# A change to a kernel

A Trainium2 kernel in raw Bass. Each change is traced through the code before it is run; then its result is given, and at the end why.

## The inputs

From the reference program:

~~~python
kernel_name = 'mk_dlrm_tower_d1_rec_r8_303dd6'
~~~

The reference program's inputs, by name, type and shape:

~~~text
dense_ctx: float32 [1024, 16]
ids: int32 [1024, 32]
tbl_0: float32 [12500, 64]
tbl_1: float32 [125000, 64]
tbl_2: float32 [1000, 64]
tbl_3: float32 [12500, 64]
tbl_4: float32 [12500, 64]
tbl_5: float32 [125000, 64]
tbl_6: float32 [12500, 64]
tbl_7: float32 [125000, 64]
tbl_8: float32 [1000, 64]
tbl_9: float32 [1000, 64]
tbl_10: float32 [1000, 64]
tbl_11: float32 [1000, 64]
tbl_12: float32 [1250, 64]
tbl_13: float32 [1000, 64]
tbl_14: float32 [1250, 64]
tbl_15: float32 [12500, 64]
tbl_16: float32 [1250, 64]
tbl_17: float32 [1000, 64]
tbl_18: float32 [12500, 64]
tbl_19: float32 [1250, 64]
tbl_20: float32 [12500, 64]
tbl_21: float32 [12500, 64]
tbl_22: float32 [1250, 64]
tbl_23: float32 [1000, 64]
tbl_24: float32 [1250, 64]
tbl_25: float32 [1250, 64]
tbl_26: float32 [1000, 64]
tbl_27: float32 [1000, 64]
tbl_28: float32 [1000, 64]
tbl_29: float32 [1000, 64]
tbl_30: float32 [1000, 64]
tbl_31: float32 [1000, 64]
W_top1: float32 [512, 512]
b_top1: float32 [512]
W_top2: float32 [512, 256]
b_top2: float32 [256]
W_top3: float32 [256, 1]
L0_rec_kernel: float32 [64, 496, 64]
~~~

## The kernel

This version passes the check below.

~~~python
from contextlib import ExitStack
from dataclasses import dataclass
import numpy as np
import concourse.bass as bass
from concourse import mybir
F32 = mybir.dt.float32
I32 = mybir.dt.int32
ALU = mybir.AluOpType
ACT = mybir.ActivationFunctionType
AX_X = mybir.AxisListType.X
P = 128
FIELDS = 32
EMBED = 64
BATCH = 1024
DENSE = 16
HID1, HID2 = 512, 256
TILES = BATCH // P
PAIRS = FIELDS * (FIELDS - 1) // 2
HALVES = 2
SLOTS = 8
BANK = SLOTS * EMBED
GROUPS = 4
GROUP = FIELDS // GROUPS
GROUP_PAIRS = GROUP // 2
@dataclass(frozen=True)
class Work:
    lower: tuple
    upper: tuple
    products: tuple
    slots: int = SLOTS
    def pieces(self):
        both = [(0, *p) for p in self.lower], [(1, *p) for p in self.upper]
        return [p for k in range(2) for side in both for p in side[k:k + 1]]
def full(m, c):
    return Work(((m, 0, SLOTS),), ((m, 0, SLOTS),), ((0, SLOTS, SLOTS * c, SLOTS * c),))
def own_first(g):
    m, f = GROUP_PAIRS * g, GROUP * g
    return Work(((m + 1, 0, 3), (m + 2, 3, 4)), ((m + 1, 0, 2), (m + 2, 2, 5)),
                ((0, 2, f, f), (2, 1, f + 3, f + 4), (3, 4, f, f)), 7)
def own_last(g):
    m, f = GROUP_PAIRS * g, GROUP * g
    return Work(((m, 0, 1), (m + 3, 1, 6)), ((m + 3, 0, 7),), ((0, 1, f + 1, f + 6), (1, 6, f, f)), 7)
def plan_blocks():
    def fulls(m):
        return [full(m, c) for c in range(m // GROUP_PAIRS)]
    blocks = [
        own_first(0), own_last(0), *fulls(4), *fulls(5), *fulls(6), own_first(1), *fulls(7), own_last(1),
        *fulls(8), *fulls(9), *fulls(10), own_first(2), *fulls(11), own_last(2),
        *fulls(12), *fulls(13), *fulls(14), own_first(3), *fulls(15)[:2], own_last(3), *fulls(15)[2:]]
    order = "SSTTTSSSTSTTTSST" "TSTTSTSSSTTSSTST"
    plan = list(zip(blocks, [kind == "T" for kind in order], strict=True))
    assert all(len(b.products) == 1 for b, turned in plan if turned)
    return plan
PLAN = plan_blocks()
BLOCKS = [b for b, _ in PLAN]
TURNED = [t for _, t in PLAN]
NB = len(BLOCKS)
NT = sum(TURNED)
NS = NB - NT
K_AT = [EMBED * sum(b.slots for b in BLOCKS[:n]) for n in range(NB + 1)]
T_INDEX = [sum(TURNED[:n]) for n in range(NB)]
S_INDEX = [n - T_INDEX[n] for n in range(NB)]
STRAIGHT_AT = [n for n in range(NB) if not TURNED[n]]
TURNED_AT = [n for n in range(NB) if TURNED[n]]
FIRST_PARTS = [(0, 4), (4, 6), (6, 8), (8, 10), (10, 12), (12, 14), (14, 16)]
SECOND_PARTS = [(0, 4), (4, 8), (8, 12), (12, 16)]
PARTS = [(0, 8), (8, 12), (12, 16)]
def parts_of(t):
    return (FIRST_PARTS, SECOND_PARTS)[t] if t < 2 else PARTS
def part_of(parts, n):
    return next(p for p, (_, stop) in enumerate(parts) if max(piece[0] for piece in BLOCKS[n].lower) < stop)
LOW = SLOTS // 2
ON_DVE = 4
USLOTS = 3
SRING = 8
H0S = 3
YS = 2
TRING = 13
EMBS = 2
GATHER_AT = [
    ("u", 9), ("u", 10), ("u", 12), ("mlp", 2), ("u", 13), ("u", 14), ("u", 15), ("u", 17), ("u", 18), ("mlp", 4),
    ("u", 19), ("u", 21), ("u", 22), ("done", 21), ("done", 22), ("u", 24), ("u", 26), ("done", 25), ("done", 26),
    ("u", 28), ("u", 29), ("u", 31), ("done", 30)]
OWN_GATHER_AT = [
    ("u", 0), ("u", 1), ("u", 3), ("done", 2), ("u", 4), ("u", 5), ("u", 6), ("u", 8), ("mlp", 0)]
FIRST_GATHERS = {10: ("turn", 0), 12: ("u", 0), 14: ("u", 1), 16: ("turn", 1), 18: ("u", 2), 20: ("u", 3),
                 21: ("turn", 2), 22: ("u", 4), 23: ("u", 5), 24: ("u", 6), 25: ("turn", 3), 26: ("u", 7),
                 27: ("u", 8), 28: ("u", 9), 29: ("turn", 4), 30: ("u", 10), 31: ("u", 11)}
SECOND_GATHERS = [
    ("u", 12), ("u", 13), ("u", 14), ("u", 15), ("turn", 5), ("u", 16), ("u", 17), ("u", 18), ("u", 19), ("u", 20),
    ("turn", 6), ("u", 21), ("u", 22), ("u", 23), ("u", 24), ("u", 25), ("u", 26), ("u", 27), ("turn", 0),
    ("u", 28), ("u", 29), ("u", 30), ("u", 31)]
assert len(GATHER_AT) + len(OWN_GATHER_AT) == FIELDS and len(SECOND_GATHERS) == len(GATHER_AT)
def gather_step(t, f):
    early = f < len(GATHER_AT)
    tile, step = (t - 1, GATHER_AT[f]) if early else (t, OWN_GATHER_AT[f - len(GATHER_AT)])
    return tile, step
def places(n):
    b = BLOCKS[n]
    found = []
    for half, side in enumerate((b.lower, b.upper)):
        with_k = {at + d: 2 * m + half for m, at, w in side for d in range(w)}
        other = {p[0] + d: p[2 + half] + d for p in b.products for d in range(p[1])}
        found += [(half * SLOTS + s, with_k[s], other[s]) for s in range(b.slots)]
    return found
def act_slots(n):
    return [s for s, _, _ in places(n)][:HALVES * BLOCKS[n].slots - ON_DVE]
ACT_COLUMN = [sum(len(act_slots(k)) for k in range(n) if not TURNED[k]) for n in range(NB)]
ON_ACT = sum(len(act_slots(n)) for n in range(NB) if not TURNED[n])
STRAIGHT = ON_ACT + NS * ON_DVE
S_CHUNKS = (STRAIGHT + DENSE) // P
T_CHUNKS = NT * HALVES * SLOTS // P
DIRECT_FROM = 3
PHASES_AT = {7: 0, 9: 1, 10: 2, 12: 3, 17: 4, 19: 5}
RELU_AT = {0: (10, 0), 1: (17, 0)}
PHASES = len(PHASES_AT)
DIRECT_TO = RELU_AT[1][0] + (RELU_AT[1][1] > 0)
FIRST_DIRECT = ACT_COLUMN[DIRECT_FROM]
STOP_DIRECT = ACT_COLUMN[DIRECT_TO]
LAST_STRAIGHT = max(n for n in range(NB) if not TURNED[n])
LAST_ON_ACT = BLOCKS[LAST_STRAIGHT].slots
LAST_SHARED = ACT_COLUMN[LAST_STRAIGHT] + LAST_ON_ACT
CHUNKS = S_CHUNKS + T_CHUNKS
QUAD = 32
PICK = T_CHUNKS * P
assert (STRAIGHT + DENSE) % P == 0 and (NT * HALVES * SLOTS) % P == 0 and CHUNKS == 4
def sum_place(b, half, d):
    return d % T_CHUNKS, QUAD * (half * HALVES + d // T_CHUNKS), b
def pair_row(i, j):
    i, j = min(i, j), max(i, j)
    return i * (2 * FIELDS - i - 1) // 2 + j - i - 1
def w1_rows():
    rows = [None] * (T_CHUNKS * P)
    for n in range(NB):
        if TURNED[n]:
            for s, j, i in places(n):
                chunk, quad, place = sum_place(T_INDEX[n], s // SLOTS, s % SLOTS // 2)
                rows[chunk * P + quad + 2 * place + s % 2] = pair_row(i, j)
    straight = [n for n in range(NB) if not TURNED[n]]
    rows += [pair_row(i, j) for n in straight for s, i, j in places(n) if s in act_slots(n)]
    rows += [pair_row(i, j) for n in straight for s, i, j in places(n) if s not in act_slots(n)]
    return rows + list(range(PAIRS, PAIRS + DENSE))
K_PER_LOAD = 2
K_WITH_PART = [4, 6, 8, 10, 12, 14, 16]
FIRST_TURN_AT = {0: 0, 2: 1, 4: 2, 7: 3, 10: 4, 16: 5, 21: 6}
EARLY_TURN_AT = 27
FIRST_EARLY_TURN_AT = 28
SECOND_TURN_AT = {0: 1, 5: 2, 12: 3}
TURN_AT = {4: 1, 12: 2}
def own_turns(t):
    return SECOND_TURN_AT if t == 1 else TURN_AT
def early_turn(t, n):
    return t + 1 < TILES and n == (EARLY_TURN_AT if t else FIRST_EARLY_TURN_AT)
def slot_uses():
    uses = []
    for t in range(TILES):
        for n in range(NB):
            if t == 0 and n in FIRST_TURN_AT:
                uses.append(("turn", 0, FIRST_TURN_AT[n]))
            uses.append(("u", t, n))
            if t > 0 and n in own_turns(t):
                uses.append(("turn", t, own_turns(t)[n]))
            if early_turn(t, n):
                uses.append(("turn", t + 1, 0))
    return uses
SLOT_USE = {use: at for at, use in enumerate(slot_uses())}
def used(t, n):
    return SLOT_USE["u", t, n] + 1
def turned(t, n):
    return SLOT_USE["turn", t, part_of(parts_of(t), n)] + 1
assert all(turned(t, n) < used(t, n) for t in range(TILES) for n in range(NB))
PORTIONS = 4
PORTION = NT // PORTIONS
LATE_SPREAD_AT, SUMS_AT, LATE_SUMS_AT, SPREAD_AT = 4, 23, 27, 31
SPREAD_COPY_AT, LOGIT_COPY_AT = (4, 9), (21, 6)
LAST_SPREAD_AT = 29
PICKS_AT = [SUMS_AT, LATE_SUMS_AT, SPREAD_AT, LATE_SPREAD_AT]
STEPS = 3
LOGIT = CHUNKS - 1
def build(nc, ids, tables, k_pairs, dense, w1, b1, w2, b2, w3, ident, pick, out):
    with ExitStack() as ctx:
        def sb(name, shape, dt=F32):
            return ctx.enter_context(nc.sbuf_tensor(name, shape, dt))
        def sem(name):
            return ctx.enter_context(nc.semaphore(name))
        k_sb = sb("k_sb", [P, K_AT[NB]])
        emb = [sb(f"emb{u}", [P, FIELDS * EMBED]) for u in range(EMBS)]
        emb_t = [sb(f"emb_t{u}", [P, FIELDS // 2, P]) for u in range(2)]
        prod_s = sb("prod_s", [P, SRING * HALVES * BANK])
        prod_t = [sb(f"prod_t{s}", [P, HALVES * BANK]) for s in range(TRING)]
        h0 = [sb(f"h0_{t}", [P, STRAIGHT + DENSE]) for t in range(H0S)]
        h0_t = sb("h0_t", [P, CHUNKS, P])
        h1_t = sb("h1_t", [P, 4, P])
        h2_t = sb("h2_t", [P, 2, P])
        y_row = sb("y_row", [1, YS * P])
        w1_sb = sb("w1_sb", [P, 4, HID1])
        w2_sb = sb("w2_sb", [P, 4, HID2])
        w3_sb = sb("w3_sb", [P, 2])
        b1_sb = sb("b1_sb", [P, 4])
        b2_sb = sb("b2_sb", [P, 2])
        id_sb = sb("id_sb", [P, P])
        pick_sb = sb("pick_sb", [P, 62])
        ids_sb = sb("ids_sb", [P, TILES, FIELDS], I32)
        u_ps = [ctx.enter_context(nc.psum_tensor(f"u_ps{s}", [P, HALVES * BANK], F32)) for s in range(USLOTS)]
        side_ps = ctx.enter_context(nc.psum_tensor("side_ps", [P, 4, P], F32))
        acc_ps = ctx.enter_context(nc.psum_tensor("acc_ps", [P, 4, P], F32))
        mlp_ps = [side_ps[:, :2], acc_ps[:, 2:]]
        first_ids_loaded = sem("first_ids_loaded")
        ids_loaded = sem("ids_loaded")
        id_loaded = sem("id_loaded")
        pick_loaded = sem("pick_loaded")
        weights_loaded = sem("weights_loaded")
        dense_loaded = [sem(f"dense_loaded{b}") for b in range(H0S)]
        first_gathered = [sem(f"first_gathered{p}") for p in range(len(FIRST_PARTS))]
        second_gathered = [sem(f"second_gathered{p}") for p in range(len(SECOND_PARTS))]
        gathered = [[sem(f"gathered{b}_{p}") for p in range(len(PARTS))] for b in range(EMBS)]
        k_loaded = [sem(f"k_loaded{c}") for c in range(K_WITH_PART[-1])]
        slot_filled = sem("slot_filled")
        slot_emptied = sem("slot_emptied")
        summed_v = sem("summed_v")
        summed_a = sem("summed_a")
        acc_copied = sem("acc_copied")
        picked = sem("picked")
        side_spread = sem("side_spread")
        mlp_part = sem("mlp_part")
        acc_emptied = sem("acc_emptied")
        logit_mm = sem("logit_mm")
        side_copied = sem("side_copied")
        last_turned = sem("last_turned")
        last_copied = sem("last_copied")
        last_h1_mm = sem("last_h1_mm")
        last_h1_a = sem("last_h1_a")
        last_h1_v = sem("last_h1_v")
        last_h2_mm = sem("last_h2_mm")
        last_h2_a = sem("last_h2_a")
        last_h2_v = sem("last_h2_v")
        y_copied = sem("y_copied")
        stored = [sem(f"stored{b}") for b in range(YS)]
        last = TILES - 1
        h1_ps = [u_ps[SLOT_USE["u", last, n] % USLOTS][:, half * BANK:half * BANK + P]
                 for n in (NB - 3, NB - 2) for half in range(2)]
        h2_ps = [u_ps[SLOT_USE["u", last, NB - 1] % USLOTS][:, half * BANK:half * BANK + P] for half in range(2)]
        spread_ps = acc_ps[:, 4 - S_CHUNKS:]
        acc = acc_ps[:].rearrange("p c b -> p (c b)")
        def buffer(t, n):
            at = (t * NS + S_INDEX[n]) % SRING
            return prod_s[:, at * HALVES * BANK:(at + 1) * HALVES * BANK]
        block = ctx.enter_context(nc.Block())
        @block.gpsimd
        def _(pool):
            pool.wait_ge(first_ids_loaded, 16)
            for t in range(TILES):
                if t == 1:
                    pool.wait_ge(ids_loaded, 16)
                for f in range(FIELDS):
                    part = next(p for p, (_, stop) in enumerate(parts_of(t)) if f < 2 * stop)
                    arrived = (first_gathered, second_gathered)[t][part] if t < 2 else gathered[t % EMBS][part]
                    if t == 0 and f in FIRST_GATHERS or t == 1 and f < len(SECOND_GATHERS):
                        kind, at = SECOND_GATHERS[f] if t else FIRST_GATHERS[f]
                        pool.wait_ge(slot_emptied, SLOT_USE[kind, 0, at] + 1)
                    elif t > 0:
                        tile, (kind, at) = gather_step(t, f)
                        if kind == "u":
                            pool.wait_ge(slot_filled, used(tile, at))
                        elif kind == "done":
                            pool.wait_ge(slot_emptied, used(tile, at))
                        else:
                            pool.wait_ge(mlp_part, (tile - 1) * PHASES + at + 1)
                    nc.gpsimd.indirect_dma_start(
                        emb[t % EMBS][:, f * EMBED:(f + 1) * EMBED], None, tables[f],
                        bass.IndirectOffsetOnAxis(ap=ids_sb[:, t, f:f + 1], axis=0),
                    ).then_inc(arrived, 16)
        @block.sync
        def _(sp):
            by_tile = ids.rearrange("(t p) f -> p t f", p=P)
            sp.dma_start(ids_sb[:, 0], by_tile[:, 0]).then_inc(first_ids_loaded, 16)
            sp.dma_start(id_sb[:], ident).then_inc(id_loaded, 16)
            sp.dma_start(ids_sb[:, 1:], by_tile[:, 1:]).then_inc(ids_loaded, 16)
            c = 0
            for p, stop in enumerate(K_WITH_PART):
                while c < stop:
                    if c == 1 or (c > 1 and c == K_WITH_PART[p - 1]):
                        first, last = FIRST_PARTS[p]
                        sp.wait_ge(first_gathered[p], 16 * 2 * (last - first))
                    cols = slice(K_AT[c * K_PER_LOAD], K_AT[min((c + 1) * K_PER_LOAD, NB)])
                    sp.dma_start(k_sb[:, cols], k_pairs[:, cols]).then_inc(k_loaded[c], 16)
                    c += 1
            sp.dma_start(pick_sb[:], pick).then_inc(pick_loaded, 16)
            def load_dense(t):
                sp.dma_start(h0[t % H0S][:, STRAIGHT:], dense[bass.ts(t, P), :]).then_inc(dense_loaded[t % H0S], 16)
            for t in range(H0S):
                load_dense(t)
            sp.dma_start(w1_sb[:], w1.rearrange("(c p) n -> p c n", p=P)).then_inc(weights_loaded, 16)
            sp.dma_start(w2_sb[:], w2.rearrange("(c p) n -> p c n", p=P)).then_inc(weights_loaded, 16)
            sp.dma_start(w3_sb[:], w3).then_inc(weights_loaded, 16)
            sp.dma_start(b1_sb[:], b1).then_inc(weights_loaded, 16)
            sp.dma_start(b2_sb[:], b2).then_inc(weights_loaded, 16)
            for t in range(TILES):
                sp.wait_ge(y_copied, t + 1)
                sp.dma_start(out[:, bass.ts(t, P)], y_row[:, bass.ts(t % YS, P)]).then_inc(stored[t % YS], 16)
                if t + H0S < TILES:
                    load_dense(t + H0S)
            for b in range(YS):
                sp.wait_ge(stored[b], 16 * (TILES // YS))
        @block.scalar
        def _(act):
            def sum_block(t, n, first, stop):
                act.wait_ge(slot_emptied, used(t, n))
                product = buffer(t, n)
                here = act_slots(n)[:LAST_ON_ACT] if (t, n) == (last, LAST_STRAIGHT) else act_slots(n)
                for at in range(first, min(stop, len(here))):
                    slot = product[:, here[at] * EMBED:(here[at] + 1) * EMBED]
                    column = ACT_COLUMN[n] + at
                    to = h0[t % H0S] if DIRECT_FROM <= n < DIRECT_TO else acc
                    done = nc.scalar.activation(slot, slot, ACT.Copy, accum_out=to[:, column:column + 1])
                    if at == len(here) - 1:
                        done.then_inc(summed_a, 1)
            def empty_acc(t):
                act.wait_ge(summed_a, t * NS + S_INDEX[DIRECT_FROM])
                nc.scalar.activation(h0[t % H0S][:, :FIRST_DIRECT], acc[:, :FIRST_DIRECT], ACT.Copy).then_inc(acc_emptied, 1)
            def copy_acc(t):
                act.wait_ge(summed_a, (t + 1) * NS)
                stop = ON_ACT if t < last else LAST_SHARED
                nc.scalar.activation(h0[t % H0S][:, STOP_DIRECT:stop], acc[:, STOP_DIRECT:stop], ACT.Copy).then_inc(acc_copied, 1)
            def copy_spread(t):
                act.wait_ge(side_spread, t + 1)
                nc.scalar.activation(h0_t[:], side_ps[:], ACT.Copy).then_inc(side_copied, 1)
            def hidden1(t):
                act.wait_ge(mlp_part, PHASES * t + 4)
                for m in range(4):
                    done = nc.scalar.activation(h1_t[:, m], mlp_ps[m // 2][:, m % 2], ACT.Relu, bias=b1_sb[:, m:m + 1])
                done.then_inc(side_copied, 1)
            def hidden2(t):
                act.wait_ge(mlp_part, PHASES * t + 6)
                for m in range(2):
                    done = nc.scalar.activation(h2_t[:, m], mlp_ps[m][:, 0], ACT.Relu, bias=b2_sb[:, m:m + 1])
                done.then_inc(side_copied, 1)
            def copy_logit(t):
                act.wait_ge(logit_mm, t + 1)
                if t + 1 < TILES:
                    act.wait_ge(picked, (t + 1) * PORTIONS + 1)
                if t >= YS:
                    act.wait_ge(stored[t % YS], 16 * (t // YS))
                nc.scalar.activation(y_row[:, bass.ts(t % YS, P)], side_ps[0:1, LOGIT], ACT.Copy).then_inc(y_copied, 1)
            for t in range(TILES):
                if t == 1:
                    act.wait_ge(weights_loaded, 80)
                for n in range(NB):
                    if n == DIRECT_FROM:
                        empty_acc(t)
                    begun = 0
                    for step, (at, sums) in ((copy_logit, LOGIT_COPY_AT), (copy_spread, SPREAD_COPY_AT),
                                             (hidden1, RELU_AT[0]), (hidden2, RELU_AT[1])):
                        if t > 0 and at == n:
                            if not TURNED[n] and sums > begun:
                                sum_block(t, n, begun, sums)
                                begun = sums
                            step(t - 1)
                    if not TURNED[n]:
                        sum_block(t, n, begun, HALVES * SLOTS)
                    if t > 0 and n == 0:
                        copy_acc(t - 1)
            copy_acc(last)
            act.wait_ge(picked, TILES * PORTIONS)
            nc.scalar.activation(h0_t[:, :T_CHUNKS], side_ps[:, :T_CHUNKS], ACT.Copy).then_inc(last_copied, 1)
            act.wait_ge(last_turned, 1)
            nc.scalar.activation(h0_t[:, T_CHUNKS:], spread_ps, ACT.Copy).then_inc(last_copied, 1)
            for m in (0, 2):
                act.wait_ge(last_h1_mm, m + 1)
                nc.scalar.activation(h1_t[:, m], h1_ps[m], ACT.Relu, bias=b1_sb[:, m:m + 1]).then_inc(last_h1_a, 1)
            act.wait_ge(last_h2_mm, 1)
            nc.scalar.activation(h2_t[:, 0], h2_ps[0], ACT.Relu, bias=b2_sb[:, 0:1]).then_inc(last_h2_a, 1)
            copy_logit(last)
        @block.vector
        def _(dve):
            def copy_turned(t, part):
                at = SLOT_USE["turn", t, part]
                dve.wait_ge(slot_filled, at + 1)
                first, last = parts_of(t)[part]
                turned_half = u_ps[at % USLOTS][:].rearrange("p (h m b) -> p m h b", h=HALVES, b=P // 2)
                nc.vector.tensor_copy(emb_t[t % 2][:, first:last, :].rearrange("p m (h b) -> p m h b", h=HALVES),
                                      turned_half[:, :last - first]).then_inc(slot_emptied, 1)
            def multiply(t, n):
                at = SLOT_USE["u", t, n]
                dve.wait_ge(slot_filled, at + 1)
                u = u_ps[at % USLOTS][:].rearrange("p (h x) -> p h x", h=HALVES)
                if TURNED[n]:
                    at = t * NT + T_INDEX[n]
                    (_, _, i0, _), = BLOCKS[n].products
                    low = emb_t[t % 2][:, i0 // 2:i0 // 2 + LOW, :].rearrange("p k b -> p (k b)")
                    done = nc.vector.tensor_tensor(
                        prod_t[at % TRING][:].rearrange("p (h x) -> p h x", h=HALVES), u,
                        low.unsqueeze(1).to_broadcast([P, HALVES, BANK]), ALU.mult)
                else:
                    at = t * NS + S_INDEX[n]
                    if at >= SRING:
                        dve.wait_ge(summed_a, at - SRING + 1)
                    product = buffer(t, n).rearrange("p (h x) -> p h x", h=HALVES)
                    by_field = emb[t % EMBS][:].rearrange("p (f e) -> p f e", e=EMBED)
                    for s, w, lower, upper in BLOCKS[n].products:
                        cols = slice(s * EMBED, (s + w) * EMBED)
                        if lower == upper:
                            low = emb[t % EMBS][:, lower * EMBED:(lower + w) * EMBED]
                            low = low.unsqueeze(1).to_broadcast([P, HALVES, w * EMBED])
                        else:
                            low = by_field[:, lower:upper + 1:upper - lower]
                        done = nc.vector.tensor_tensor(product[:, :, cols], u[:, :, cols], low, ALU.mult)
                done.then_inc(slot_emptied, 1)
            def sum_two(t, k):
                first, second = STRAIGHT_AT[k], STRAIGHT_AT[k + 1]
                dve.wait_ge(slot_emptied, used(t, second))
                if (t, second) == (last, LAST_STRAIGHT):
                    upper = buffer(t, second)[:, BANK:BANK + (ON_ACT - LAST_SHARED) * EMBED]
                    nc.vector.tensor_reduce(h0[t % H0S][:, LAST_SHARED:ON_ACT],
                                            upper.rearrange("p (n e) -> p n e", e=EMBED), AX_X, ALU.add)
                step = HALVES * BANK + (BLOCKS[second].slots - BLOCKS[first].slots) * EMBED
                start = (t * NS + k) % SRING * HALVES * BANK + (SLOTS + BLOCKS[first].slots - ON_DVE) * EMBED
                column = ON_ACT + k * ON_DVE
                nc.vector.tensor_reduce(h0[t % H0S][:, column:column + 2 * ON_DVE].rearrange("p (k n) -> p k n", k=2),
                                        two_runs(start, step), AX_X, ALU.add).then_inc(summed_v, 1)
            def two_runs(start, step):
                both = prod_s[:, start:start + 2 * step] if start + 2 * step <= SRING * HALVES * BANK else None
                if both is None:
                    both = prod_s[:, start + ON_DVE * EMBED - step:start + ON_DVE * EMBED + step]
                    return both.rearrange("p (k x) -> p k x", k=2)[:, :, step - ON_DVE * EMBED:].rearrange(
                        "p k (n e) -> p k n e", e=EMBED)
                return both.rearrange("p (k x) -> p k x", k=2)[:, :, :ON_DVE * EMBED].rearrange(
                    "p k (n e) -> p k n e", e=EMBED)
            for t in range(TILES):
                for n in range(NB):
                    if t == 0 and n in FIRST_TURN_AT:
                        copy_turned(0, FIRST_TURN_AT[n])
                    multiply(t, n)
                    if t > 0 and n in own_turns(t):
                        copy_turned(t, own_turns(t)[n])
                    if early_turn(t, n):
                        copy_turned(t + 1, 0)
                    if n > 0 and not TURNED[n - 1] and S_INDEX[n - 1] % 2 == 1:
                        sum_two(t, S_INDEX[n - 1] - 1)
                if not TURNED[NB - 1]:
                    sum_two(t, NS - 2)
            dve.wait_ge(weights_loaded, 80)
            for m in (1, 3):
                dve.wait_ge(last_h1_mm, m + 1)
                nc.vector.tensor_scalar(h1_t[:, m], h1_ps[m], b1_sb[:, m:m + 1], 0.0, ALU.add, ALU.max,
                                        ).then_inc(last_h1_v, 1)
            dve.wait_ge(last_h2_mm, 2)
            nc.vector.tensor_scalar(h2_t[:, 1], h2_ps[1], b2_sb[:, 1:2], 0.0, ALU.add, ALU.max).then_inc(last_h2_v, 1)
        @block.tensor
        def _(pe):
            def slot_free(at):
                if at >= USLOTS:
                    pe.wait_ge(slot_emptied, at - USLOTS + 1)
                return u_ps[at % USLOTS]
            def turn_part(t, part):
                first, stop = parts_of(t)[part]
                if t < 2:
                    pe.wait_ge((first_gathered, second_gathered)[t][part], 16 * 2 * (stop - first))
                else:
                    pe.wait_ge(gathered[t % EMBS][part], 16 * 2 * (stop - first) * (t // EMBS))
                u = slot_free(SLOT_USE["turn", t, part])
                for m in range(first, stop):
                    for half in range(HALVES):
                        rows = slice(half * P // 2, (half + 1) * P // 2)
                        at = half * BANK + (m - first) * P // 2
                        done = nc.tensor.transpose(u[:, at:at + P // 2],
                                                   emb[t % EMBS][rows, 2 * m * EMBED:(2 * m + 2) * EMBED],
                                                   id_sb[rows, rows])
                done.then_inc(slot_filled, 1)
            def block_u(t, n):
                at = SLOT_USE["u", t, n]
                if turned(t, n) > at - USLOTS + 1:
                    pe.wait_ge(slot_emptied, turned(t, n))
                u = slot_free(at)
                if t == 0:
                    pe.wait_ge(k_loaded[n // K_PER_LOAD], 16)
                if TURNED[n]:
                    (m, _, _), = BLOCKS[n].lower
                    for d in range(LOW):
                        for half in range(HALVES):
                            rows = slice(half * EMBED, (half + 1) * EMBED)
                            done = nc.tensor.matmul(
                                u[:, half * BANK + d * P:half * BANK + (d + 1) * P],
                                k_sb[rows, K_AT[n] + d * P:K_AT[n] + (d + 1) * P],
                                emb_t[t % 2][rows, m], start=True, stop=True)
                else:
                    for half, m, s, w in BLOCKS[n].pieces():
                        rows = slice(half * EMBED, (half + 1) * EMBED)
                        done = nc.tensor.matmul(
                            u[:, half * BANK + s * EMBED:half * BANK + (s + w) * EMBED], emb_t[t % 2][rows, m],
                            k_sb[rows, K_AT[n] + s * EMBED:K_AT[n] + (s + w) * EMBED], start=True, stop=True)
                done.then_inc(slot_filled, 1)
            def pick_sums(t, first, stop):
                for b in range(first, stop):
                    at = t * NT + b
                    pe.wait_ge(slot_emptied, used(t, TURNED_AT[b]))
                    for half in range(HALVES):
                        for d in range(0, LOW, T_CHUNKS):
                            _, quad, place = sum_place(b, half, d)
                            cols = slice(half * BANK + d * P, half * BANK + d * P + PICK)
                            done = nc.tensor.matmul(
                                side_ps[quad:quad + QUAD, :T_CHUNKS].rearrange("p c b -> p (c b)"),
                                pick_sb[:, 30 - 2 * place:62 - 2 * place], prod_t[at % TRING][:, cols],
                                start=(b == 0), stop=(b == NT - 1))
                done.then_inc(picked, 1)
            def sums(t):
                if t > 0:
                    logit(t - 1)
                pick_sums(t, 0, PORTION)
            def late_sums(t):
                if t > 0:
                    pe.wait_ge(y_copied, t)
                pick_sums(t, PORTION, 2 * PORTION)
            def late_spread(t):
                pick_sums(t, 3 * PORTION, NT)
                spread_straight(t, side_ps[:, T_CHUNKS:]).then_inc(side_spread, 1)
            def spread_straight(t, to):
                pe.wait_ge(dense_loaded[t % H0S], 16 * (t // H0S + 1))
                pe.wait_ge(summed_v, (t + 1) * NS // 2)
                pe.wait_ge(acc_copied, t + 1)
                for c in range(S_CHUNKS):
                    done = nc.tensor.transpose(to[:, c], h0[t % H0S][:, c * P:(c + 1) * P], id_sb[:])
                return done
            def layer(to, weights, x, swapped, m0, m1):
                for c in range(4):
                    for half, m in enumerate((m1, m0) if swapped else (m0, m1)):
                        rows = slice(half * P // 2, (half + 1) * P // 2)
                        done = nc.tensor.matmul(to[m], weights[rows, c, m * P:(m + 1) * P], x[rows, c],
                                                start=(not swapped and c == 0), stop=(swapped and c == 3))
                done.then_inc(mlp_part, 1)
            def hidden(t, phase):
                if phase == 0:
                    pe.wait_ge(side_copied, STEPS * t + 1)
                    pe.wait_ge(acc_emptied, t + 2)
                elif phase == 4:
                    pe.wait_ge(side_copied, STEPS * t + 2)
                else:
                    pe.wait_ge(mlp_part, PHASES * t + phase)
                pair, swapped = phase // 2, phase % 2 == 1
                if pair < 2:
                    layer([mlp_ps[m // 2][:, m % 2] for m in range(4)], w1_sb, h0_t, swapped, pair, pair + 2)
                else:
                    layer([mlp_ps[m][:, 0] for m in range(2)], w2_sb, h1_t, swapped, 0, 1)
            def logit(t):
                pe.wait_ge(side_copied, STEPS * t + 3)
                logit_sums().then_inc(logit_mm, 1)
            def logit_sums():
                for c in range(2):
                    done = nc.tensor.matmul(side_ps[0:1, LOGIT], w3_sb[:, c:c + 1], h2_t[:, c],
                                            start=(c == 0), stop=(c == 1))
                return done
            def last_hidden1(m, first, stop):
                for c in range(first, stop):
                    done = nc.tensor.matmul(h1_ps[m], w1_sb[:, c, m * P:(m + 1) * P], h0_t[:, c],
                                            start=(c == 0), stop=(c == CHUNKS - 1))
                return done
            def last_hidden2():
                pe.wait_ge(slot_emptied, used(last, NB - 1))
                for c in range(4):
                    if c % 2 == 0:
                        pe.wait_ge(last_h1_a, c // 2 + 1)
                    else:
                        pe.wait_ge(last_h1_v, c // 2 + 1)
                    for m in range(2):
                        done = nc.tensor.matmul(h2_ps[m], w2_sb[:, c, m * P:(m + 1) * P], h1_t[:, c],
                                                start=(c == 0), stop=(c == 3))
                        if c == 3:
                            done.then_inc(last_h2_mm, 1)
            pe.wait_ge(id_loaded, 16)
            for t in range(TILES):
                if t == 1:
                    pe.wait_ge(weights_loaded, 80)
                for n in range(NB):
                    if t == 0 and n in FIRST_TURN_AT:
                        turn_part(0, FIRST_TURN_AT[n])
                    block_u(t, n)
                    if t > 0:
                        if n == LATE_SPREAD_AT:
                            late_spread(t - 1)
                        if n in own_turns(t):
                            turn_part(t, own_turns(t)[n])
                        if n in PHASES_AT:
                            hidden(t - 1, PHASES_AT[n])
                    if n == SUMS_AT:
                        if t == 0:
                            pe.wait_ge(pick_loaded, 16)
                        sums(t)
                    if n == LATE_SUMS_AT:
                        late_sums(t)
                    if early_turn(t, n):
                        turn_part(t + 1, 0)
                    if n == (SPREAD_AT if t + 1 < TILES else LAST_SPREAD_AT):
                        pick_sums(t, 2 * PORTION, 3 * PORTION)
            pick_sums(last, 3 * PORTION, NT)
            spread_straight(last, spread_ps).then_inc(last_turned, 1)
            pe.wait_ge(slot_emptied, used(last, NB - 2))
            pe.wait_ge(last_copied, 1)
            for m in range(4):
                last_hidden1(m, 0, T_CHUNKS)
            pe.wait_ge(last_copied, 2)
            for m in range(4):
                last_hidden1(m, T_CHUNKS, CHUNKS).then_inc(last_h1_mm, 1)
            last_hidden2()
            pe.wait_ge(last_h2_a, 1)
            pe.wait_ge(last_h2_v, 1)
            logit_sums().then_inc(logit_mm, 1)
def by_partition(v):
    return np.ascontiguousarray(np.asarray(v).reshape(-1, P).T)
def k_by_block(k):
    blocks = np.empty((HALVES * EMBED, K_AT[NB]), k.dtype)
    for n in range(NB):
        for s, with_k, other in places(n):
            pair = k[:, pair_row(with_k, other)]
            half, at = s // SLOTS, K_AT[n] + s % SLOTS * EMBED
            blocks[half * EMBED:(half + 1) * EMBED, at:at + EMBED] = pair if with_k > other else pair.T
    return blocks
def kernel(**inputs):
    import concourse.bacc as bacc
    from concourse.bass_utils import run_bass_kernel_spmd
    pick = np.zeros((P, 62), np.float32)
    pick[:EMBED, 30] = 1
    pick[EMBED:, 31] = 1
    arrays = {
        "ids": np.asarray(inputs["ids"]),
        "k_pairs": np.ascontiguousarray(k_by_block(np.asarray(inputs["L0_rec_kernel"]))),
        "dense": np.asarray(inputs["dense_ctx"]),
        "w1": np.asarray(inputs["W_top1"])[w1_rows()],
        "b1": by_partition(inputs["b_top1"]),
        "w2": np.asarray(inputs["W_top2"]),
        "b2": by_partition(inputs["b_top2"]),
        "w3": by_partition(inputs["W_top3"]),
        "ident": np.eye(P, dtype=np.float32),
        "pick": pick,
    }
    for f in range(FIELDS):
        arrays[f"tbl_{f}"] = np.asarray(inputs[f"tbl_{f}"])
    nc = bacc.Bacc("TRN2", target_bir_lowering=False, num_devices=1)
    ap = {n: nc.dram_tensor(n, a.shape, mybir.dt.from_np(a.dtype), kind="ExternalInput").ap()
          for n, a in arrays.items()}
    out = nc.dram_tensor("out", (1, BATCH), F32, kind="ExternalOutput").ap()
    build(nc, ap["ids"], [ap[f"tbl_{f}"] for f in range(FIELDS)], ap["k_pairs"], ap["dense"],
          ap["w1"], ap["b1"], ap["w2"], ap["b2"], ap["w3"], ap["ident"], ap["pick"], out)
    r = run_bass_kernel_spmd(nc, [arrays], core_ids=[0])
    return r.results[0]["out"].reshape(BATCH, 1)
~~~

## The check

Each version is built for the chip and then run in the instruction-level simulator with its race detector on. The run must end, and the outputs must be finite and agree with the reference within bounds. A version can fail by a data race, a semaphore race, a deadlock, NaN or inf, wrong values, a read of memory that it has not written, or a refusal by the build. The simulator fills memory that was never written with NaN and refuses most reads of bytes that still belong to an earlier tile.

## Change 1, to the kernel above

~~~diff
--- before.py
+++ after.py
@@ -47,7 +47,7 @@
         own_first(0), own_last(0), *fulls(4), *fulls(5), *fulls(6), own_first(1), *fulls(7), own_last(1),
         *fulls(8), *fulls(9), *fulls(10), own_first(2), *fulls(11), own_last(2),
         *fulls(12), *fulls(13), *fulls(14), own_first(3), *fulls(15)[:2], own_last(3), *fulls(15)[2:]]
-    order = "SSTTTSSSTSTTTSST" "TSTTSTSSSTTSSTST"
+    order = "SSTTTSTSTSTTTSST" "TSTTSTSTSTTSSTST"
     plan = list(zip(blocks, [kind == "T" for kind in order], strict=True))
     assert all(len(b.products) == 1 for b, turned in plan if turned)
     return plan
@@ -70,7 +70,7 @@
 def part_of(parts, n):
     return next(p for p, (_, stop) in enumerate(parts) if max(piece[0] for piece in BLOCKS[n].lower) < stop)
 LOW = SLOTS // 2
-ON_DVE = 4
+ON_DVE = 3
 USLOTS = 3
 SRING = 8
 H0S = 3
@@ -105,41 +105,71 @@
     return found
 def act_slots(n):
     return [s for s, _, _ in places(n)][:HALVES * BLOCKS[n].slots - ON_DVE]
-ACT_COLUMN = [sum(len(act_slots(k)) for k in range(n) if not TURNED[k]) for n in range(NB)]
-ON_ACT = sum(len(act_slots(n)) for n in range(NB) if not TURNED[n])
-STRAIGHT = ON_ACT + NS * ON_DVE
-S_CHUNKS = (STRAIGHT + DENSE) // P
+STRAIGHT = sum(HALVES * BLOCKS[n].slots for n in STRAIGHT_AT)
+CHUNKS = 4
+QUAD = 32
+QUADS = P // QUAD
 T_CHUNKS = NT * HALVES * SLOTS // P
+IN_CHUNKS = T_CHUNKS * P // (HALVES * SLOTS)
+EXTRA = NT - IN_CHUNKS
+S_CHUNKS = CHUNKS - T_CHUNKS
+PICK = T_CHUNKS * P
+GAP = EXTRA * HALVES * 2
+SHARED = QUAD - GAP
+assert T_CHUNKS == 2 and S_CHUNKS == 2 and STRAIGHT + DENSE == P + QUADS * SHARED
 DIRECT_FROM = 3
 PHASES_AT = {7: 0, 9: 1, 10: 2, 12: 3, 17: 4, 19: 5}
 RELU_AT = {0: (10, 0), 1: (17, 0)}
 PHASES = len(PHASES_AT)
 DIRECT_TO = RELU_AT[1][0] + (RELU_AT[1][1] > 0)
-FIRST_DIRECT = ACT_COLUMN[DIRECT_FROM]
-STOP_DIRECT = ACT_COLUMN[DIRECT_TO]
-LAST_STRAIGHT = max(n for n in range(NB) if not TURNED[n])
+LAST_STRAIGHT = max(STRAIGHT_AT)
+LAST_DIRECT = max(n for n in STRAIGHT_AT if n < DIRECT_TO)
 LAST_ON_ACT = BLOCKS[LAST_STRAIGHT].slots
-LAST_SHARED = ACT_COLUMN[LAST_STRAIGHT] + LAST_ON_ACT
-CHUNKS = S_CHUNKS + T_CHUNKS
-QUAD = 32
-PICK = T_CHUNKS * P
-assert (STRAIGHT + DENSE) % P == 0 and (NT * HALVES * SLOTS) % P == 0 and CHUNKS == 4
+def shared_column(i):
+    return i // SHARED * QUAD + GAP + i % SHARED
+def straight_columns():
+    in_pairs = NS * ON_DVE
+    spare = [shared_column(i) for i in range(in_pairs, QUADS * SHARED - DENSE)]
+    inside = [(n, at) for n in STRAIGHT_AT for at in range(len(act_slots(n))) if DIRECT_FROM <= n < DIRECT_TO]
+    outside = [(n, at) for n in STRAIGHT_AT for at in range(len(act_slots(n))) if not DIRECT_FROM <= n < DIRECT_TO]
+    in_row = [key for key in outside if key[0] < DIRECT_FROM] + inside[:len(inside) - len(spare)]
+    in_row += [key for key in outside if key[0] >= DIRECT_TO]
+    assert len(in_row) == P
+    return {**{key: P + at for at, key in enumerate(in_row)}, **dict(zip(inside[len(inside) - len(spare):], spare))}
+ACT_COLUMN = straight_columns()
+FIRST_DIRECT = P + sum(len(act_slots(n)) for n in STRAIGHT_AT if n < DIRECT_FROM)
+STOP_DIRECT = ACT_COLUMN[min(n for n in STRAIGHT_AT if n >= DIRECT_TO), 0]
+LAST_SHARED = ACT_COLUMN[LAST_STRAIGHT, LAST_ON_ACT]
+DENSE_AT = P - DENSE
+assert SHARED % (2 * ON_DVE) == 0 and shared_column(QUADS * SHARED - DENSE) == DENSE_AT
+def pair_column(k):
+    return shared_column(k * ON_DVE)
 def sum_place(b, half, d):
-    return d % T_CHUNKS, QUAD * (half * HALVES + d // T_CHUNKS), b
+    if b < IN_CHUNKS:
+        return d % T_CHUNKS, QUAD * (half * HALVES + d // T_CHUNKS), b
+    return T_CHUNKS, QUAD * d, (b - IN_CHUNKS) * HALVES + half
 def pair_row(i, j):
     i, j = min(i, j), max(i, j)
     return i * (2 * FIELDS - i - 1) // 2 + j - i - 1
 def w1_rows():
-    rows = [None] * (T_CHUNKS * P)
+    rows = [None] * (CHUNKS * P)
     for n in range(NB):
         if TURNED[n]:
             for s, j, i in places(n):
                 chunk, quad, place = sum_place(T_INDEX[n], s // SLOTS, s % SLOTS // 2)
                 rows[chunk * P + quad + 2 * place + s % 2] = pair_row(i, j)
-    straight = [n for n in range(NB) if not TURNED[n]]
-    rows += [pair_row(i, j) for n in straight for s, i, j in places(n) if s in act_slots(n)]
-    rows += [pair_row(i, j) for n in straight for s, i, j in places(n) if s not in act_slots(n)]
-    return rows + list(range(PAIRS, PAIRS + DENSE))
+        else:
+            by_slot = {s: pair_row(i, j) for s, j, i in places(n)}
+            on_act = act_slots(n)
+            for at, s in enumerate(on_act):
+                rows[T_CHUNKS * P + ACT_COLUMN[n, at]] = by_slot[s]
+            k = S_INDEX[n]
+            for at, s in enumerate(sorted(set(by_slot) - set(on_act))):
+                rows[T_CHUNKS * P + pair_column(k // 2 * 2) + k % 2 * ON_DVE + at] = by_slot[s]
+    for i in range(DENSE):
+        rows[T_CHUNKS * P + DENSE_AT + i] = PAIRS + i
+    assert sorted(rows) == list(range(PAIRS + DENSE))
+    return rows
 K_PER_LOAD = 2
 K_WITH_PART = [4, 6, 8, 10, 12, 14, 16]
 FIRST_TURN_AT = {0: 0, 2: 1, 4: 2, 7: 3, 10: 4, 16: 5, 21: 6}
@@ -169,9 +199,9 @@
 def turned(t, n):
     return SLOT_USE["turn", t, part_of(parts_of(t), n)] + 1
 assert all(turned(t, n) < used(t, n) for t in range(TILES) for n in range(NB))
-PORTIONS = 4
-PORTION = NT // PORTIONS
-LATE_SPREAD_AT, SUMS_AT, LATE_SUMS_AT, SPREAD_AT = 4, 23, 27, 31
+PORTION_AT = [0, 4, 8, 13, 18]
+PORTIONS = len(PORTION_AT) - 1
+LATE_SPREAD_AT, SUMS_AT, LATE_SUMS_AT, SPREAD_AT = 4, 22, 27, 31
 SPREAD_COPY_AT, LOGIT_COPY_AT = (4, 9), (21, 6)
 LAST_SPREAD_AT = 29
 PICKS_AT = [SUMS_AT, LATE_SUMS_AT, SPREAD_AT, LATE_SPREAD_AT]
@@ -188,7 +218,7 @@
         emb_t = [sb(f"emb_t{u}", [P, FIELDS // 2, P]) for u in range(2)]
         prod_s = sb("prod_s", [P, SRING * HALVES * BANK])
         prod_t = [sb(f"prod_t{s}", [P, HALVES * BANK]) for s in range(TRING)]
-        h0 = [sb(f"h0_{t}", [P, STRAIGHT + DENSE]) for t in range(H0S)]
+        h0 = [sb(f"h0_{t}", [P, S_CHUNKS * P]) for t in range(H0S)]
         h0_t = sb("h0_t", [P, CHUNKS, P])
         h1_t = sb("h1_t", [P, 4, P])
         h2_t = sb("h2_t", [P, 2, P])
@@ -240,7 +270,6 @@
         h1_ps = [u_ps[SLOT_USE["u", last, n] % USLOTS][:, half * BANK:half * BANK + P]
                  for n in (NB - 3, NB - 2) for half in range(2)]
         h2_ps = [u_ps[SLOT_USE["u", last, NB - 1] % USLOTS][:, half * BANK:half * BANK + P] for half in range(2)]
-        spread_ps = acc_ps[:, 4 - S_CHUNKS:]
         acc = acc_ps[:].rearrange("p c b -> p (c b)")
         def buffer(t, n):
             at = (t * NS + S_INDEX[n]) % SRING
@@ -287,7 +316,7 @@
                     c += 1
             sp.dma_start(pick_sb[:], pick).then_inc(pick_loaded, 16)
             def load_dense(t):
-                sp.dma_start(h0[t % H0S][:, STRAIGHT:], dense[bass.ts(t, P), :]).then_inc(dense_loaded[t % H0S], 16)
+                sp.dma_start(h0[t % H0S][:, DENSE_AT:P], dense[bass.ts(t, P), :]).then_inc(dense_loaded[t % H0S], 16)
             for t in range(H0S):
                 load_dense(t)
             sp.dma_start(w1_sb[:], w1.rearrange("(c p) n -> p c n", p=P)).then_inc(weights_loaded, 16)
@@ -310,7 +339,7 @@
                 here = act_slots(n)[:LAST_ON_ACT] if (t, n) == (last, LAST_STRAIGHT) else act_slots(n)
                 for at in range(first, min(stop, len(here))):
                     slot = product[:, here[at] * EMBED:(here[at] + 1) * EMBED]
-                    column = ACT_COLUMN[n] + at
+                    column = ACT_COLUMN[n, at]
                     to = h0[t % H0S] if DIRECT_FROM <= n < DIRECT_TO else acc
                     done = nc.scalar.activation(slot, slot, ACT.Copy, accum_out=to[:, column:column + 1])
                     if at == len(here) - 1:
@@ -320,7 +349,7 @@
                 nc.scalar.activation(h0[t % H0S][:, :FIRST_DIRECT], acc[:, :FIRST_DIRECT], ACT.Copy).then_inc(acc_emptied, 1)
             def copy_acc(t):
                 act.wait_ge(summed_a, (t + 1) * NS)
-                stop = ON_ACT if t < last else LAST_SHARED
+                stop = HALVES * P if t < last else LAST_SHARED
                 nc.scalar.activation(h0[t % H0S][:, STOP_DIRECT:stop], acc[:, STOP_DIRECT:stop], ACT.Copy).then_inc(acc_copied, 1)
             def copy_spread(t):
                 act.wait_ge(side_spread, t + 1)
@@ -361,10 +390,10 @@
                     if t > 0 and n == 0:
                         copy_acc(t - 1)
             copy_acc(last)
-            act.wait_ge(picked, TILES * PORTIONS)
-            nc.scalar.activation(h0_t[:, :T_CHUNKS], side_ps[:, :T_CHUNKS], ACT.Copy).then_inc(last_copied, 1)
+            act.wait_ge(side_spread, TILES)
+            nc.scalar.activation(h0_t[:, :CHUNKS - 1], side_ps[:, :CHUNKS - 1], ACT.Copy).then_inc(last_copied, 1)
             act.wait_ge(last_turned, 1)
-            nc.scalar.activation(h0_t[:, T_CHUNKS:], spread_ps, ACT.Copy).then_inc(last_copied, 1)
+            nc.scalar.activation(h0_t[:, CHUNKS - 1], acc_ps[:, CHUNKS - 1], ACT.Copy).then_inc(last_copied, 1)
             for m in (0, 2):
                 act.wait_ge(last_h1_mm, m + 1)
                 nc.scalar.activation(h1_t[:, m], h1_ps[m], ACT.Relu, bias=b1_sb[:, m:m + 1]).then_inc(last_h1_a, 1)
@@ -410,12 +439,12 @@
                 first, second = STRAIGHT_AT[k], STRAIGHT_AT[k + 1]
                 dve.wait_ge(slot_emptied, used(t, second))
                 if (t, second) == (last, LAST_STRAIGHT):
-                    upper = buffer(t, second)[:, BANK:BANK + (ON_ACT - LAST_SHARED) * EMBED]
-                    nc.vector.tensor_reduce(h0[t % H0S][:, LAST_SHARED:ON_ACT],
+                    upper = buffer(t, second)[:, BANK:BANK + (HALVES * P - LAST_SHARED) * EMBED]
+                    nc.vector.tensor_reduce(h0[t % H0S][:, LAST_SHARED:],
                                             upper.rearrange("p (n e) -> p n e", e=EMBED), AX_X, ALU.add)
                 step = HALVES * BANK + (BLOCKS[second].slots - BLOCKS[first].slots) * EMBED
                 start = (t * NS + k) % SRING * HALVES * BANK + (SLOTS + BLOCKS[first].slots - ON_DVE) * EMBED
-                column = ON_ACT + k * ON_DVE
+                column = pair_column(k)
                 nc.vector.tensor_reduce(h0[t % H0S][:, column:column + 2 * ON_DVE].rearrange("p (k n) -> p k n", k=2),
                                         two_runs(start, step), AX_X, ALU.add).then_inc(summed_v, 1)
             def two_runs(start, step):
@@ -426,6 +455,8 @@
                         "p k (n e) -> p k n e", e=EMBED)
                 return both.rearrange("p (k x) -> p k x", k=2)[:, :, :ON_DVE * EMBED].rearrange(
                     "p k (n e) -> p k n e", e=EMBED)
+            for sums in h0:
+                nc.vector.memset(sums[:, :P].rearrange("p (q r) -> p q r", q=QUADS)[:, :, :GAP], 0.0)
             for t in range(TILES):
                 for n in range(NB):
                     if t == 0 and n in FIRST_TURN_AT:
@@ -490,37 +521,48 @@
                             u[:, half * BANK + s * EMBED:half * BANK + (s + w) * EMBED], emb_t[t % 2][rows, m],
                             k_sb[rows, K_AT[n] + s * EMBED:K_AT[n] + (s + w) * EMBED], start=True, stop=True)
                 done.then_inc(slot_filled, 1)
-            def pick_sums(t, first, stop):
-                for b in range(first, stop):
+            def pick_sums(t, portion):
+                for b in range(PORTION_AT[portion], PORTION_AT[portion + 1]):
                     at = t * NT + b
                     pe.wait_ge(slot_emptied, used(t, TURNED_AT[b]))
                     for half in range(HALVES):
-                        for d in range(0, LOW, T_CHUNKS):
-                            _, quad, place = sum_place(b, half, d)
-                            cols = slice(half * BANK + d * P, half * BANK + d * P + PICK)
-                            done = nc.tensor.matmul(
-                                side_ps[quad:quad + QUAD, :T_CHUNKS].rearrange("p c b -> p (c b)"),
-                                pick_sb[:, 30 - 2 * place:62 - 2 * place], prod_t[at % TRING][:, cols],
-                                start=(b == 0), stop=(b == NT - 1))
+                        if b < IN_CHUNKS:
+                            for d in range(0, LOW, T_CHUNKS):
+                                _, quad, place = sum_place(b, half, d)
+                                cols = slice(half * BANK + d * P, half * BANK + d * P + PICK)
+                                done = nc.tensor.matmul(
+                                    side_ps[quad:quad + QUAD, :T_CHUNKS].rearrange("p c b -> p (c b)"),
+                                    pick_sb[:, 30 - 2 * place:62 - 2 * place], prod_t[at % TRING][:, cols],
+                                    start=(b == 0), stop=(b == IN_CHUNKS - 1))
+                        else:
+                            for d in range(LOW):
+                                chunk, quad, place = sum_place(b, half, d)
+                                cols = slice(half * BANK + d * P, half * BANK + (d + 1) * P)
+                                done = nc.tensor.matmul(
+                                    side_ps[quad:quad + QUAD, chunk],
+                                    pick_sb[:, 30 - 2 * place:62 - 2 * place], prod_t[at % TRING][:, cols],
+                                    start=(b == IN_CHUNKS and half == 0), stop=False)
                 done.then_inc(picked, 1)
             def sums(t):
                 if t > 0:
                     logit(t - 1)
-                pick_sums(t, 0, PORTION)
+                pick_sums(t, 0)
             def late_sums(t):
                 if t > 0:
                     pe.wait_ge(y_copied, t)
-                pick_sums(t, PORTION, 2 * PORTION)
+                pick_sums(t, 1)
             def late_spread(t):
-                pick_sums(t, 3 * PORTION, NT)
-                spread_straight(t, side_ps[:, T_CHUNKS:]).then_inc(side_spread, 1)
-            def spread_straight(t, to):
+                pick_sums(t, 3)
+                spread_shared(t)
+                spread_row(t, side_ps[:, CHUNKS - 1]).then_inc(side_spread, 1)
+            def spread_shared(t):
                 pe.wait_ge(dense_loaded[t % H0S], 16 * (t // H0S + 1))
                 pe.wait_ge(summed_v, (t + 1) * NS // 2)
+                pe.wait_ge(summed_a, t * NS + S_INDEX[LAST_DIRECT] + 1)
+                return nc.tensor.matmul(side_ps[:, T_CHUNKS], h0[t % H0S][:, :P], id_sb[:], start=False, stop=True)
+            def spread_row(t, to):
                 pe.wait_ge(acc_copied, t + 1)
-                for c in range(S_CHUNKS):
-                    done = nc.tensor.transpose(to[:, c], h0[t % H0S][:, c * P:(c + 1) * P], id_sb[:])
-                return done
+                return nc.tensor.transpose(to, h0[t % H0S][:, P:], id_sb[:])
             def layer(to, weights, x, swapped, m0, m1):
                 for c in range(4):
                     for half, m in enumerate((m1, m0) if swapped else (m0, m1)):
@@ -590,16 +632,17 @@
                     if early_turn(t, n):
                         turn_part(t + 1, 0)
                     if n == (SPREAD_AT if t + 1 < TILES else LAST_SPREAD_AT):
-                        pick_sums(t, 2 * PORTION, 3 * PORTION)
-            pick_sums(last, 3 * PORTION, NT)
-            spread_straight(last, spread_ps).then_inc(last_turned, 1)
+                        pick_sums(t, 2)
+            pick_sums(last, 3)
+            spread_shared(last).then_inc(side_spread, 1)
+            spread_row(last, acc_ps[:, CHUNKS - 1]).then_inc(last_turned, 1)
             pe.wait_ge(slot_emptied, used(last, NB - 2))
             pe.wait_ge(last_copied, 1)
             for m in range(4):
-                last_hidden1(m, 0, T_CHUNKS)
+                last_hidden1(m, 0, CHUNKS - 1)
             pe.wait_ge(last_copied, 2)
             for m in range(4):
-                last_hidden1(m, T_CHUNKS, CHUNKS).then_inc(last_h1_mm, 1)
+                last_hidden1(m, CHUNKS - 1, CHUNKS).then_inc(last_h1_mm, 1)
             last_hidden2()
             pe.wait_ge(last_h2_a, 1)
             pe.wait_ge(last_h2_v, 1)
~~~

### Trace

1. The hunks, in order.
   - `order`: two more T blocks. `ON_DVE`: 4 to 3.
   - Layout constants: `h0` stays 256 columns. Columns 0..127 are a shared chunk (gap, DVE sums, some ACT sums, dense) and columns 128..255 are a row chunk.
   - `sum_place` and `w1_rows`: extra turned blocks go to chunk 2, and the weight rows are permuted to match.
   - `PORTION_AT`, `SUMS_AT`: pick schedule 4/4/5/5, with the first portion at n = 22.
   - `spread_ps` is removed. `load_dense` targets `DENSE_AT:P`.
   - `sum_block` uses a keyed column. `copy_acc` stops at 256. The tail copies three chunks, then one.
   - `sum_two`: new columns. DVE memsets the gaps of each `h0`.
   - PE: `pick_sums`, `spread_shared`, `spread_row` and the tail.

2. Counts. The first half of `order` has T at 2, 3, 4, 6, 8, 10, 11, 12, 15. The second half has T at 16, 18, 19, 21, 23, 25, 26, 29, 31. So NT = 18 and NS = 14, with S at 0, 1, 5, 7, 9, 13, 14, 17, 20, 22, 24, 27, 28, 30. The own blocks 0, 1, 5, 7, 14, 17, 27, 30 are all S, so the one-product assertion holds. STRAIGHT = 2(8·7 + 6·8) = 208, IN_CHUNKS = 16, EXTRA = 2, GAP = 8 and SHARED = 24. Then 208 + 16 = 224 = 128 + 96, and that assertion holds too.

3. Columns. ACT sums are 11 per own block and 13 per full block. Blocks below 3 give 22. Inside blocks 5, 7, 9, 13, 14 give 59, and blocks from 17 on give 85. The spare list is i = 42..79, which is 38 long, so 21 inside sums stay in the row: 22 + 21 + 85 = 128. FIRST_DIRECT = 128 + 22 = 150, STOP_DIRECT = 171 and LAST_SHARED = 252. `shared_column(80)` = 3·32 + 8 + 8 = 112 = DENSE_AT. The layout is self-consistent.

4. Is the `prod_t` ring of 13 still safe with 18 blocks per tile? DVE multiply has no wait of its own on picks; it relies on PE issuing the pick before the fill it waits for. Block b = 13 is n = 23 and reuses the slot of b = 0, which is picked at n = 22 before `block_u` 23. Blocks 14, 15, 16 reuse 1, 2, 3. Block 17 at n = 31 reuses b = 4, picked at n = 27. In the next tile, b = 3 (n = 6) reuses b = 8, picked at n = 31. The Trainium skill states that matmuls start and complete in program order, so each fill signal follows the picks.

5. Do the accumulation bits hold? Chunk 2 of a quadrant begins with `start=(b == IN_CHUNKS and half == 0)`, over 32 partitions and 128 columns, after block 15 is complete. Clearing bits leaves the data of chunks 0 and 1 intact. The later half, block 17 and `spread_shared` with `start=False` then add. The gap columns of `h0` must be zero so that the final matmul adds nothing to picked rows, and the shared columns meet zero picked sums. This is sound only if the zeros survive in `h0`.

6. `two_runs` with `ON_DVE` 3: the pair's ring position is even. At position 6 the fallback slice ends at the second run's own end, at most 8192, so it stays in bounds. On the last tile the upper slice covers 256 − 252 = 4 slots, matching 11 − 7.

7. Who else writes `h0` columns 0..127? One unchanged line is `nc.scalar.activation(h0[t % H0S][:, :FIRST_DIRECT], acc[:, :FIRST_DIRECT], ACT.Copy).then_inc(acc_emptied, 1)`. Its start is still column 0. Before the change FIRST_DIRECT counted ACT columns from 0, so the slice held exactly the sums of blocks below DIRECT_FROM. Now it is 0:150, although those sums occupy only 128..149.

8. Does anything write `acc[:, 0:128]` before this read? In tile 0 ACT runs blocks 0 and 1 with `accum_out=to[:, column:column + 1]` at columns 128..149 of `acc`. At n = 3 it calls `empty_acc(0)`, which waits `summed_a >= 0 + S_INDEX[3]` = 2. That wait is satisfied after block 1. The other writes to `acc_ps` are `mlp_ps[1]` = columns 256 and up, from tile 1 on, the last `spread_row` at chunk 3, and the ACT sums of blocks from 17 on, at 171..255. No printed line ever writes `acc` columns 0..127. On every schedule the copy reads 128 columns of PSUM that were never written. They hold NaN, which would go into `h0[0][:, 0:128]` if the read went through.

9. Would later writes repair it? Gap columns 0..7, 32..39, 64..71, 96..103 are zeroed once by the memset before tile 0's products, and nothing rewrites them. They would therefore stay NaN, and `spread_shared` would multiply NaN by identity rows and spread it over the matching rows of the chunk. So the damage cannot be masked.

10. The same line also races.
    - DVE at n = 2 calls `sum_two(0, 0)`, writing `h0[0]` columns 8..13 after waiting only on slots. ACT's copy waits on `summed_a`, and its last `slot_emptied` wait is for block 1. Neither side waits for the other's write.
    - The dense DMA to 112..127 is awaited only by PE through `dense_loaded`, so it too is unordered with ACT's write. That load is queued behind the k loads, so it comes later.
    - The memset precedes the multiplies whose `slot_emptied` signal ACT waits for, so it is not the clearest pair.

11. Remaining places. The SP tail and PE tail waits match: `side_spread` reaches 8 = TILES on the last `spread_shared`, and ACT waits for it before PE waits `last_copied`. `summed_a` for LAST_DIRECT = 14 is t·14 + 7, reached before phase work needs it. No cycle appears. The memset operand is an ordinary SBUF pattern on VectorE.

12. Forecast. The layout, ring and picking hold up; the unshifted slice in `empty_acc` does not. The read of never-written `acc` columns is met in tile 0 on every schedule. NaN on the way is its consequence. The DVE/ACT overlap on columns 8..13 is the rival report, at the same instruction. The unwritten read is ranked first.

Verdict before the run: it reads memory that it has not written, or goes out of bounds (chance of passing: 3 in 100).

### Result

The version read memory that it had not written, or went out of bounds.

~~~text
RuntimeError: Attempt to read data for psum tensor acc_ps (id: 5) accessed memory that's partially uninitialized
~~~

## Trying a fix

Steps 7 and 8 found it: `empty_acc` still starts at column 0, while the sums below `DIRECT_FROM` now sit at 128..149. The unwritten columns 0..127 make its read of `acc_ps` (id: 5) "partially uninitialized". Both slices must start at `P`, which also ends step 10's overlap.

~~~diff
--- before.py
+++ after.py
@@ -347,5 +347,5 @@
             def empty_acc(t):
                 act.wait_ge(summed_a, t * NS + S_INDEX[DIRECT_FROM])
-                nc.scalar.activation(h0[t % H0S][:, :FIRST_DIRECT], acc[:, :FIRST_DIRECT], ACT.Copy).then_inc(acc_emptied, 1)
+                nc.scalar.activation(h0[t % H0S][:, P:FIRST_DIRECT], acc[:, P:FIRST_DIRECT], ACT.Copy).then_inc(acc_emptied, 1)
             def copy_acc(t):
                 act.wait_ge(summed_a, (t + 1) * NS)
~~~

The copy now covers 128..149, all written by ACT for blocks 0 and 1, and leaves the zeroed gaps, the DVE sums and the dense columns alone. `copy_acc` covers only 171..255, or 171..251 on the last tile, all written as well. No count or space changes. The remaining risk is a fault hidden behind the early stop, most likely in the `start=False` accumulation of chunk 2 or its waits; by count, the bits and the product ring hold. Chance of passing: 90 in 100.

The patched version passed the check.

The run confirms that the copy of columns 128..149 in `empty_acc` is accepted and that the outputs agree; the `start=False` accumulation and its waits, left as risks in the forecast, passed with it, and so did the product ring (the patched version was not run on a chip). The patch cures the fault. It adds no order, gives up no part of the change, and no other printed slice needs the same shift.

## Why change 1 failed

The deciding rule is the stated check's: no read of memory that the kernel has not written. Before the change FIRST_DIRECT counted ACT columns from 0, so a slice starting at 0 held exactly the written sums.

A chip's results would be harmed (not run). The Trainium skill's PSUM page says that data persists between kernels within a process, so the copy would put leftover values (0.0 in a fresh process, by the same page) over the shared half of `h0`: the zeroed gaps, any DVE sums already there and, on tiles after the first, dense values that have likely landed before the copy.

The trace in hindsight. Steps 7 and 8 decided it, and their finding that nothing writes `acc` columns 0..127 holds. The counts hold on recount: 18 T and 14 S blocks, 22 + 21 + 85 = 128, then 150, 171 and 252.

The result settles that the unwritten read is reported ahead of the DVE/ACT overlap of step 10. That race, and the unordered dense DMA, were not reported by any run; the patched version has neither, since its copy starts at column 128. Step 10's "so it comes later" is not guaranteed: nothing that SP waits for before that load depends on ACT's copy. Step 9's lasting NaN was not reached, because the read itself was refused.

To carry over. When a change shifts a column layout by a base offset, check every slice with an implicit start of 0 whose end is a derived constant, and ask who writes each column from 0 up to the new base.
